# A change to a kernel

A Trainium2 kernel in raw Bass. Each change is traced through the code before it is run; then its result is given, and at the end why.

## The inputs

From the reference program:

~~~python
kernel_name = 'mk_seq_preln_d1_jaxref_r4_f5af25'
~~~

The reference program's inputs, by name, type and shape:

~~~text
L0_attn_x: float32 [4, 1024, 256]
L0_attn_w_qkv: float32 [256, 3072]
L0_attn_w_conv: float32 [16, 1, 13, 1]
L0_attn_w_fc: float32 [1024, 256]
L0_attn_b_fc: float32 [256]
L0_ffn_router_w: float32 [8, 256]
L0_ffn_w_gate: float32 [8, 512, 256]
L0_ffn_w_up: float32 [8, 512, 256]
L0_ffn_w_down: float32 [8, 256, 512]
~~~

## The kernel

This version passes the check below. Parts that the changes do not touch are left out, as marked.

~~~python
import math
from contextlib import ExitStack
import concourse.bass as bass
from concourse import mybir
F32 = mybir.dt.float32
I32 = mybir.dt.int32
U32 = mybir.dt.uint32
ALU = mybir.AluOpType
ACT = mybir.ActivationFunctionType
AX = mybir.AxisListType.X
P = 128
B, N, D = 4, 1024, 256
H, DH, M = 16, 64, 64
INNER = H * DH
J = H // 2
KD = D // P
RT = N // P
ITERS = 6
# ... lines 19 to 24 left out
NQ = B * J
# ... lines 26 to 49 left out
NP2 = NQ // 2
# ... lines 51 to 93 left out
def last_bank(n):
    return 2 if n == 4 * ITERS - 1 else 4 + 2 * (n % 2)
# ... lines 96 to 106 left out
    def __init__(self, eng, sem):
        self.eng, self.sem, self.base, self.n = eng, sem, 0, 0
    def step(self, ins):
        ins.then_inc(self.sem, 1)
        self.n += 1
    def sync(self):
        self.eng.wait_ge(self.sem, self.base + self.n)
    def link(self, ins):
        self.step(ins)
        self.sync()
    def enter(self, i, per_turn):
        self.start, self.per_turn, self.n0 = self.base + self.n, per_turn, self.n
        self.base, self.n = self.start + i * per_turn, 0
    def leave(self, turns):
        assert self.n == self.per_turn, (self.n, self.per_turn)
        self.base, self.n = self.start + turns * self.per_turn, 0
def layer(nc, x, w_qkv, wq_t, wk_t, conv_band, w_fc, b_fc, router_t, w_gu, w_down, out):
    with ExitStack() as ctx:
        def sb(name, words):
            return ctx.enter_context(nc.sbuf_tensor(name, [P, words], F32))
        def sem(name):
            return ctx.enter_context(nc.semaphore(name))
        def dram(name, shape):
            return nc.dram_tensor(name, shape, F32, kind="Internal").ap()
        xnt_d = dram("xnt_d", (B, P, KD * PADN))
        xs_d = dram("xs_d", (ZROW + P, ROW))
        mem = sb("mem", 50500)
        def at(start, words):
            return mem[:, start:start + words]
# ... lines 136 to 148 stand in the diff
        xm_at = 4 * SQ + 3 * KD * PADN
        xm = at(xm_at, KD * B * M).rearrange("p (k c) -> p k c", k=KD)
        lead_at = xm_at + KD * B * M
        stats = at(lead_at, B * RT * 6).rearrange("p (b t c) -> p b t c", b=B, t=RT)
        mv = at(lead_at + B * RT * 6, B * RT * 2).rearrange("p (b t c) -> p b t c", b=B, t=RT)
        ve, rs, nb, tmp = (at(lead_at + B * RT * (8 + i), B * RT).rearrange("p (b t) -> p b t", b=B) for i in range(4))
        assert lead_at + B * RT * 12 <= 6 * SQ
        pmx = at(xm_at, 2 * 2 * P).rearrange("p (t c) -> p t c", t=2)
        psum = at(xm_at + 2 * 2 * P, 2 * 2 * P).rearrange("p (t c) -> p t c", t=2)
        sums = at(xm_at + 4 * 2 * P, 2 * 2 * P).rearrange("p (u c) -> p u c", u=2)
# ... lines 159 to 165 stand in the diff
        o = 9 * SQ
        o += KD * PADN
        wqt = at(o, J * D).rearrange("p (j c) -> p j c", j=J); o += J * D
        wkt = at(o, J * D).rearrange("p (j c) -> p j c", j=J)
        wk_at = o
        o += J * D
        wv = at(o, KD * INNER).rearrange("p (k c) -> p k c", k=KD)
        o += KD * INNER
        wfc = at(o, J * D).rearrange("p (j c) -> p j c", j=J)
        e3s = [at(a, RT * 2 * P).rearrange("p (t c) -> p t c", t=RT) for a in (o, SQ, wk_at, o + J * D)]
        ro = o + J * D + 2 * INNER
        def routing(*dims):
            nonlocal ro
            words = math.prod(dims)
            ro += words
            names = "abc"[:len(dims)]
            return at(ro - words, words).rearrange(f"p ({' '.join(names)}) -> p {' '.join(names)}",
                                                   **dict(zip(names[1:], dims[1:])))
        ab, t1, t2, hot, pos = (routing(G, E) for _ in range(5))
        gap, gap_exp, one_hot, cnt, both = (routing(2, G, E) for _ in range(5))
        top = routing(2, G)
        first_e = routing(G)[:, :]
        weight, slot = routing(2, G), routing(2, G)
        assert ro <= 50496
        o += J * D
        ex = at(o, 2 * INNER).rearrange("p (u c) -> p u c", u=2); o += 2 * INNER
        wts = at(o, 8 * M).rearrange("p (u s c) -> p u s c", u=2, s=4)
        utb = at(o, KD * 2 * P).rearrange("p (k c) -> p k c", k=KD)
        o += RT * P + KD * P
        assert o <= 50500
        xbs = [at(a, RT * D).rearrange("p (t c) -> p t c", t=RT) for a in (0, HQ, 9 * SQ + KD * PADN + 3 * J * D,
# ... lines 197 to 199 left out
        pm = at(2 * SQ, NQ * D).rearrange("p (b j c) -> p b j c", b=B, j=J)
# ... lines 201 to 205 left out
        xr = at(8 * SQ + HQ, XR * D).rearrange("p (u c) -> p u c", u=XR)
        x1t = at(8 * SQ + HQ + XR * D, G * KD * P).rearrange("p (v k c) -> p v k c", v=G, k=KD)
        assert HQ + XR * D + G * KD * P <= SQ
# ... lines 209 to 237 left out
        eye1, eye_shift, eye_quad = (eyes[:, i * M:(i + 1) * M] for i in range(3))
        tri = sb("tri", P)
        ones = sb("ones", P)
# ... lines 241 to 247 left out
        zz = small[:, 192:200]
# ... lines 249 to 253 left out
        r3 = small[:, 440:448]
# ... lines 255 to 259 left out
        before = small[:, 248:312].rearrange("p (e f) -> p e f", e=E)
        mx2, sm2s, ri2 = (small[:, 288 + 32 * i:320 + 32 * i] for i in range(3))
# ... lines 262 to 270 left out
        def bank(i, n=1):
            return ps[:, i * 512:(i + n) * 512]
        S = {}
        def s(name):
            if name not in S:
                S[name] = sem(name)
            return S[name]
        def wait_alone(eng, name, count):
            eng.wait_ge(s(name), count)
            eng.sem_inc(s("passed"), 1)
# ... lines 281 to 288 left out
        def _(sp):
# ... lines 290 to 314 left out
            def first_rows():
                sp.wait_ge(s("c2_sim"), 3 * CT)
                sp.wait_ge(s("d_early"), 1)
                e = sp.value_load(early[0:1, 0:1].bitcast(I32), min_val=0, max_val=E - 1)
                sp.dma_start(wgu_e, w_gu[bass.ds(e, 1)].rearrange("o k p g f -> p (o k) g f")).then_inc(s("e_w_in"), 16)
                for u in range(2):
                    for v in range(G):
                        sp.wait_ge(s(f"d_sc{u}{v}"), 32 * sent_before(EARLY + 1, u, v))
                r = sp.value_load(early[0:1, 1:2].bitcast(I32), min_val=0, max_val=(E - 1) * REGION)
                sp.dma_start(xs_e, xs_d[bass.ds(r, EROWS), :].rearrange("(u p) c -> p u c", p=P)).then_inc(s("e_xs_in"), 16)
            sp.wait_ge(s("c1_ut"), NP2 - 3)
            sp.dma_start(wfc, w_fc.rearrange("(j p) c -> p j c", p=P)).then_inc(s("w_in"), 16)
            sp.wait_ge(s("c1_sim"), 2 * NP2)
# ... lines 328 to 332 left out
            sp.wait_ge(s("p_wt_mm"), NQ // 4)
# ... lines 334 to 336 left out
            for i in range(QT + 4):
# ... lines 338 to 352 left out
                if i == PLACED[EARLY] + 2:
                    first_rows()
# ... lines 355 to 391 left out
        def _(pool):
# ... lines 393 to 406 left out
            ch.link(pool.tensor_tensor(eye1, ident[:, 0:M], ident[:, M:P], ALU.add))
            for eye, c in ((eye_shift, 3.5), (eye_quad, 2.75)):
                ch.link(pool.tensor_scalar(eye, eye1, c, 0.0, ALU.mult, ALU.add))
            ch.link(pool.memset(ones[:, :], 1.0))
            ch.link(pool.memset(validf[:, :], 1.0))
            ch.link(pool.affine_select(out=tri[:, :], in_=ones[:, :], compare_op=ALU.is_gt, fill=0.0,
                                       base=0, pattern=[[1, P]], channel_multiplier=-1))
            ch.link(pool.affine_select(out=validf[:, 0:1], in_=validf[:, 0:1], compare_op=ALU.is_ge, fill=0.0,
                                       base=-HALO, pattern=[[0, 1]], channel_multiplier=1))
            ch.link(pool.affine_select(out=validf[:, 1:2], in_=validf[:, 1:2], compare_op=ALU.is_ge, fill=0.0,
                                       base=LAST + HALO - 1, pattern=[[0, 1]], channel_multiplier=-1))
            ch.link(pool.memset(shift[:, :], 0.0))
            ch.link(pool.affine_select(out=shift[:, :], in_=shift[:, :], compare_op=ALU.not_equal, fill=1.0,
                                       base=-HALO, pattern=[[-1, TO]], channel_multiplier=1))
            ch.link(pool.iota(ecol.bitcast(I32), pattern=[[1, E]], base=-E, channel_multiplier=0))
            ch.link(pool.iota(ebase.bitcast(I32), pattern=[[REGION, E]], base=0, channel_multiplier=0))
            ch.link(pool.iota(t_tau[:, :].bitcast(I32), pattern=[[1, TAB]], base=0, channel_multiplier=0))
            ch.link(pool.memset(upto, 1.0))
            ch.link(pool.affine_select(out=upto, in_=upto, compare_op=ALU.is_ge, fill=0.0,
                                       base=0, pattern=[[1, E], [-1, E]], channel_multiplier=0))
            ch.link(pool.iota(tokid.bitcast(I32), pattern=[[P, G], [0, 2]], base=0, channel_multiplier=1))
            ch.link(pool.memset(pad[:, :], 0.0))
            ch.link(pool.iota(pad[:, D + 1:D + 2].bitcast(I32), pattern=[[0, 1]], base=2 * TOK, channel_multiplier=1))
            pool.sem_inc(s("consts"), 1)
            for b in range(B):
                pool.wait_ge(s("a_guess"), b + 1)
                r, w = rs[:, b], tmp[:, b]
                for _ in range(3):
                    ch.link(pool.tensor_tensor(w, r, r, ALU.mult))
                    ch.link(pool.tensor_tensor(w, w, ve[:, b], ALU.mult))
                    ch.link(pool.tensor_scalar(w, w, -0.5, 1.5, ALU.mult, ALU.add))
                    ch.link(pool.tensor_tensor(r, r, w, ALU.mult))
                ch.link(pool.tensor_tensor(w, mv[:, b, :, 0], r, ALU.mult))
# ... lines 440 to 451 stand in the diff
            for c in range(2):
                for q in range(2):
                    ch.link(pool.iota(xd[:, :, :, c, D + 2 + q].bitcast(I32), pattern=[[0, 2], [0, G]], base=0 if c == q else 2 * TOK,
                                      channel_multiplier=0))
            pool.tensor_tensor(band, band, shift[:, :].unsqueeze(1).to_broadcast([P, H, TO]), ALU.add)\
                .then_inc(s("band_ok"), 1)
            pool.wait_ge(s("bfc_in"), 16)
            def weigh(q):
                u = q % 2
                pool.wait_ge(s("c2_rinv"), q + 1)
                if q >= 2:
                    pool.wait_ge(s("c2_conv"), q - 1)
                pool.tensor_tensor(a1[:, u], ex[:, u].rearrange("p (h c) -> p h c", h=H),
                                   ri[:, 16 * u:16 * u + 16].unsqueeze(2).to_broadcast([P, H, M]),
                                   ALU.mult).then_inc(s("c2_a1"), 1)
            def add_bias(m):
                pool.wait_ge(s(f"c2_xr_in{m % XR}"), 16 * (m // XR + 1))
                pool.tensor_tensor(xr[:, m % XR], xr[:, m % XR], bfc, ALU.add).then_inc(s("c2_xrb"), 1)
            def scatter(g, v):
                m, (u, v) = GROUPS[g][0] + v, (HOME[g][0], HOME[g][1] + v)
                wait_alone(pool, "c2_norm", m + 1)
                wait_alone(pool, "d_meta", g + 1)
                for c in range(2):
                    pool.indirect_dma_start(
                        out=xs_d, out_offset=bass.IndirectOffsetOnAxis(ap=idx[:, u, v, c:c + 1].bitcast(U32), axis=0),
                        in_=xd[:, u, v, c], in_offset=None).then_inc(s(f"d_sc{u}{v}"), 16)
            def sent_at(g, h):
                i = PLACED[g] + (h if g < LATE else 0)
                return i + 1 if QT <= i <= QT + 1 else i
# ... lines 481 to 514 left out
        def _(act):
            act.wait_ge(s("a_consts"), 1)
            act.activation(zz[:, 6:7], ident[:, 0:1], ACT.Identity, bias=ident[:, 1:2], scale=ident[:, 2:3])
            def normalise(b):
                act.wait_ge(s("a_rs"), b + 1)
                for t in ACT_ROWS[b]:
                    act.activation(xna[:, b, t], xbs[b][:, t], ACT.Identity, bias=nb[:, b, t:t + 1], scale=rs[:, b, t:t + 1])\
                       .then_inc(s("a_xn_act"), 1)
            def columns_out(b):
                for n, ts in enumerate(CHUNKS):
# ... lines 525 to 527 left out
                    for k in range(KD):
# ... lines 529 to 532 left out
                        act.activation(xnts[b][:, k, at_:at_ + P * len(ts)].rearrange("p (t c) -> p t c", t=len(ts)),
                                       product[:, :, 0:P], ACT.Copy).then_inc(s("a_xnt"), 1)
                        lm = M * b + RT * ts[0]
                        act.activation(xm[:, k, lm:lm + RT * len(ts)].rearrange("p (t c) -> p t c", t=len(ts)),
                                       product[:, :, P:P + RT], ACT.Copy).then_inc(s("a_xnt"), 1)
                if b >= 1:
                    act.wait_ge(s("a_xnt"), 12 * (b + 1) - (2 * KD if b == B - 1 else 0))
                    act.dma_start(xnt_d[b].rearrange("p (k n) -> p k n", k=KD), xnts[b]).then_inc(s("a_xnt_out"), 16)
            for b in range(B):
                normalise(b)
                columns_out(b)
            for j in range(J):
                act.wait_ge(s("b_lm"), 2 * j + 1)
                act.activation(q_p[:, j], bank(2 * j % 8)[:, 0:B * M], ACT.Copy, scale=DH ** -0.5 / (N // M))\
                   .then_inc(s("b_q"), 1)
            for n in range(2 * KD * 2):
                k, j = n // 4, 2 * (n % 4)
                act.wait_ge(s("c1_g3mm"), n + 1)
                for i in range(2):
                    act.activation(g3[:, :, k, 2 * (j + i)], bank(2 * (n % 4))[:, 256 * i:256 * i + 256].rearrange("p (b c) -> p b c", b=B),
                                   ACT.Copy).then_inc(s("c1_g3a"), 1)
            def c1_raw(p):
                m, h = p // 2, p % 2
                act.wait_ge(s("c1_sim"), p + 1)
                if m >= 4:
                    act.wait_ge(s("c1_ut"), m - 3)
                act.activation(e3s[m % 4][:, 4 * h:4 * h + 4], bank(2 * h, 2).rearrange("p (t c) -> p t c", t=4), ACT.Copy)\
                   .then_inc(s("c1_raw"), 1)
            def c1_exp(m):
                act.wait_ge(s("c1_sub"), m + 1)
                act.activation(e3s[m % 4], e3s[m % 4], ACT.Exp).then_inc(s("c1_exp"), 1)
            def c1_tokens_out(m):
                act.wait_ge(s("c1_ut"), m + 1)
                if m >= 1:
                    act.wait_ge(s("c1_v3mm"), m)
                act.activation(utb, bank(6).rearrange("p (k c) -> p k c", k=KD), ACT.Copy).then_inc(s("c1_utb"), 1)
# ... lines 569 to 574 stand in the diff
                    act.wait_ge(s("i_second"), n - 1)
                product = bank(2 * (n % 2), 2).rearrange("p (q c) -> p q c", q=8)
                for c in (0, M):
                    act.activation(mw[:, n % 2, :, c:c + M], product[:, :, c:c + M], ACT.Copy, scale=0.25).then_inc(s("i_mw"), 1)
            c1_raw(0)
            c1_raw(1)
            c1_raw(2)
            sim2_exp(0)
            sim2_exp(1)
            c1_raw(3)
            c1_raw(4)
            c1_exp(0)
            c1_raw(5)
            c1_exp(1)
            for m in range(1, NP2):
                c1_tokens_out(m - 1)
                if m + 1 < NP2:
                    c1_exp(m + 1)
                if m + 2 < NP2:
                    c1_raw(2 * m + 4)
# ... lines 595 to 617 stand in the diff
                act.wait_ge(s("c2_g1mm"), n + 1)
                for i in range(2):
                    act.activation(g1[:, :, k, 2 * (j + i)], bank(6)[:, 256 * i:256 * i + 256].rearrange("p (b c) -> p b c", b=B),
                                   ACT.Copy, scale=DH ** -0.5).then_inc(s("c2_g1a"), 1)
            act.wait_ge(s("a_xnt_out"), 16 * (B - 1))
            g1_even_heads(0)
            values_out(0)
            values_out(1)
            for g in range(1, NQ // 4):
                if g < NQ // 4 - 1:
                    values_out(g + 1)
                g1_even_heads(g)
            def norm_rows(g, v):
                m, (u, v) = GROUPS[g][0] + v, (HOME[g][0], HOME[g][1] + v)
                act.wait_ge(s("c2_rs"), g + 1)
                if sent_before(g, u, v):
                    act.wait_ge(s(f"d_sc{u}{v}"), 32 * sent_before(g, u, v))
                act.activation(xd[:, u, v, :, 0:D], x1[:, m % X1].unsqueeze(1).to_broadcast([P, 2, D]), ACT.Identity,
                               bias=nbg[:, u, v:v + 1], scale=rsg[:, u, v:v + 1]).then_inc(s("c2_norm"), 1)
            def norm_columns(g, h):
                act.wait_ge(s("c2_tp"), PAIRS[g] + h + 1)
                if g >= 1:
                    act.wait_ge(s("c2_lgmm"), LOGITS[g])
                act.activation(x1t[:, 2 * h:2 * h + 2], bank(7).rearrange("p (v k c) -> p v k c", v=2, k=KD), ACT.Copy)\
                   .then_inc(s("c2_x1t"), 1)
            def conv_out(q):
                t = q % CT
                rows = TO if t < CT - 1 else LAST
                act.wait_ge(s("c2_conv"), q + 1)
# ... lines 647 to 651 left out
                act.activation(cvt[:, :, at_:at_ + first], product[:, :, 0:first], ACT.Copy).then_inc(s("c2_cvt"), 1)
                if first < rows:
                    act.activation(cvt[:, :, 0:rows - first], product[:, :, first:rows], ACT.Copy).then_inc(s("c2_cvt"), 1)
# ... lines 655 to 657 left out
            def gap_exponentials(g):
                n = GROUPS[g][1]
                act.wait_ge(s("d_hot"), g + 1)
                act.activation(gap_exp[:, :, 0:n], gap[:, :, 0:n], ACT.Exp, scale=-1.0).then_inc(s("d_exp"), 1)
            def rows_transposed(a):
# ... lines 663 to 666 left out
                act.activation(xst[:, a % 2, :, 0:n * P], bank(7)[:, 0:KD * n * P].rearrange("p (k c) -> p k c", k=KD), ACT.Copy)\
# ... lines 668 to 673 left out
            def later_down_weights(a):
                if ORDER[a] == 0:
                    act.wait_ge(s("d_rest"), 2)
                for q in range(1, Q):
# ... lines 678 to 680 left out
                    act.activation(w_d_c[:, q - 1], w_d_s[:, e], ACT.Copy).then_inc(s("m_quad"), 1)
            def inner_columns(n):
# ... lines 683 to 686 left out
                act.activation(hidt, bank(5).rearrange("p (f c) -> p f c", f=4), ACT.Copy).then_inc(s("m_quad"), 1)
# ... lines 688 to 728 left out
        def _(dve):
# ... lines 730 to 781 left out
                ch.link(dve.tensor_tensor(pmx, pmx, e3[:, 6:8], ALU.max))
                dve.tensor_tensor(pmx[:, 0], pmx[:, 0], pmx[:, 1], ALU.max).then_inc(s("c1_mx"), 1)
            def c1_column_max(m):
                u = 2 * (m % 2)
                dve.wait_ge(s("c1_mtp"), m + 1)
                dve.tensor_reduce(mx[:, u:u + 2], bank(4)[:, 0:2 * P].rearrange("p (u t) -> p u t", u=2), AX, ALU.max)\
                   .then_inc(s("c1_col"), 1)
            def c1_less_max(m):
                e3 = e3s[m % 4]
                dve.wait_ge(s("c1_bc"), m + 1)
                dve.tensor_tensor(e3, e3, bank(5)[:, 0:2 * P].unsqueeze(1).to_broadcast([P, RT, 2 * P]), ALU.subtract)\
                   .then_inc(s("c1_sub"), 1)
            def c1_sums(m):
                dve.wait_ge(s("c1_exp"), m + 1)
                if m >= 2:
                    dve.wait_ge(s("c1_stp"), m - 1)
                e3 = e3s[m % 4]
                ch.link(dve.tensor_tensor(psum, e3[:, 0:2], e3[:, 2:4], ALU.add))
                ch.link(dve.tensor_tensor(psum, psum, e3[:, 4:6], ALU.add))
                ch.link(dve.tensor_tensor(psum, psum, e3[:, 6:8], ALU.add))
                dve.tensor_tensor(sums[:, m % 2], psum[:, 0], psum[:, 1], ALU.add).then_inc(s("c1_sum"), 1)
            def c1_inverse_sums(m):
                u = 2 * (m % 2)
                dve.wait_ge(s("c1_stp"), m + 1)
                ch.link(dve.tensor_reduce(s3[:, u:u + 2], bank(4)[:, 2 * P:4 * P].rearrange("p (u t) -> p u t", u=2), AX, ALU.add))
                dve.reciprocal(r3[:, u:u + 2], s3[:, u:u + 2]).then_inc(s("c1_r3"), 1)
            def c1_values(m):
                u = 2 * (m % 2)
                dve.wait_ge(s("c1_r3"), m + 1)
# ... lines 811 to 817 stand in the diff
                dve.wait_ge(s("b_sim2"), b + 1)
                pg = bank(6 + b % 2).rearrange("p (q c) -> p q c", q=J)
                ch.link(dve.tensor_reduce(mx2[:, sl], pg, AX, ALU.max))
                dve.tensor_tensor(sm2[:, sl], pg, mx2[:, sl].unsqueeze(2).to_broadcast([P, J, M]), ALU.subtract)\
                   .then_inc(s("b_sub"), 1)
            def sim2_weigh(b):
                sl = slice(J * b, J * b + J)
                dve.wait_ge(s("b_exp"), b + 1)
                ch.link(dve.tensor_reduce(sm2s[:, sl], sm2[:, sl], AX, ALU.add))
# ... lines 827 to 837 stand in the diff
            sim2_less_max(1)
            c1_column_max(0)
            c1_first_max(1)
            c1_max(1)
            c1_less_max(0)
            c1_column_max(1)
            c1_first_max(2)
            sim2_weigh(0)
            c1_max(2)
            c1_less_max(1)
            c1_column_max(2)
            c1_sums(0)
            sim2_weigh(1)
            c1_sums(1)
            for m in range(1, NP2):
                if m + 1 < NP2:
                    c1_less_max(m + 1)
                if m == 2:
                    sim2_less_max(2)
# ... lines 857 to 869 stand in the diff
                    c1_max(m + 2)
                    c1_column_max(m + 2)
                if m == 2:
                    sim2_weigh(2)
                    sim2_weigh(3)
                if m + 1 < NP2:
                    c1_sums(m + 1)
                if m == 4:
# ... lines 878 to 888 stand in the diff
                    dve.reciprocal(zz[:, 1:2], zz[:, 0:1]).then_inc(s("b_scale"), 1)
            c1_inverse_sums(NP2 - 1)
            def quadratic(n):
                dve.wait_ge(s("i_mw"), 2 * n + 1)
                if n >= 2:
                    dve.wait_ge(s("i_second"), n - 1)
                dve.scalar_tensor_tensor(out=quad[:, n % 2], in0=mw[:, n % 2, :, 0:M], scalar=4.0,
                                         in1=eye_quad.unsqueeze(1).to_broadcast([P, 8, M]),
                                         op0=ALU.mult, op1=ALU.add).then_inc(s("i_quad"), 1)
            def next_values(n):
                gs = slice(8 * (n % 4), 8 * (n % 4) + 8)
                dve.wait_ge(s("i_second"), n + 1)
                c = 0 if n < 4 * (ITERS - 1) else M
                to, product = yu[:, gs, c:2 * M], bank(last_bank(n), 2).rearrange("p (q c) -> p q c", q=8)[:, :, c:2 * M]
                dve.scalar_tensor_tensor(out=to, in0=to, scalar=27.0 / 32, in1=product, op0=ALU.mult, op1=ALU.subtract)\
                   .then_inc(s("i_yu"), 1)
            quadratic(0)
            quadratic(1)
            c1_values(NP2 - 1)
            next_values(0)
            for n in range(2, 4 * ITERS):
                quadratic(n)
                next_values(n - 1)
            def g1_odd_heads(n):
                k, j = n // 4, 2 * (n % 4)
                dve.wait_ge(s("c2_g1mm"), n + 1)
                for i in range(2):
                    dve.tensor_scalar(g1[:, :, k, 2 * (j + i) + 1], bank(7)[:, 256 * i:256 * i + 256].rearrange("p (b c) -> p b c", b=B),
                                      DH ** -0.5, None, ALU.mult).then_inc(s("c2_g1b"), 1)
            dve.wait_ge(s("a_xnt_out"), 16 * (B - 1))
            g1_odd_heads(0)
            next_values(4 * ITERS - 1)
            for g in range(NQ // 4):
# ... lines 922 to 974 left out
            def choices(g):
# ... lines 976 to 983 left out
                for c in range(2):
# ... lines 985 to 988 left out
                    ch.link(dve.tensor_reduce(top[:, c, 0:n], lg, AX, ALU.max))
# ... lines 990 to 992 left out
                    ch.link(dve.tensor_reduce(first_e[:, 0:n], t1[:, 0:n], AX, ALU.min))
                    ch.link(dve.tensor_tensor(one_hot[:, c, 0:n], bc(first_e[:, 0:n]), ec(ecol), ALU.is_equal))
                dve.tensor_tensor(hot[:, 0:n], one_hot[:, 0, 0:n], one_hot[:, 1, 0:n], ALU.add).then_inc(s("d_hot"), 1)
            def slots(g):
# ... lines 997 to 1003 left out
                ch.link(dve.tensor_reduce(w, t, AX, ALU.add))
# ... lines 1005 to 1017 left out
                ch.link(dve.tensor_reduce(slot[:, :, 0:n], t, AX, ALU.add))
                dve.tensor_copy(idx[:, u, v0:v0 + n].rearrange("p v c -> p c v").bitcast(I32), slot[:, :, 0:n])\
                   .then_inc(s("d_meta"), 1)
            def less_max(q):
# ... lines 1022 to 1024 left out
                ch.link(dve.tensor_reduce(m, sc, AX, ALU.max))
# ... lines 1026 to 1029 left out
            def inverse_sums(q):
# ... lines 1031 to 1033 left out
                ch.link(dve.tensor_reduce(sums, ex[:, u].rearrange("p (h c) -> p h c", h=H), AX, ALU.add))
# ... lines 1035 to 1042 left out
            def choose_early():
                ch.link(dve.tensor_tensor(n_e, run[:, :], ebase, ALU.subtract))
                ch.link(dve.tensor_reduce(tc[:, 0:1], n_e, AX, ALU.max))
                ch.link(dve.scalar_tensor_tensor(out=te, in0=n_e, scalar=tc[:, 0:1], in1=ecol, op0=ALU.is_equal, op1=ALU.mult))
                ch.link(dve.tensor_reduce(tc[:, 0:1], te, AX, ALU.min))
# ... lines 1048 to 1060 left out
            def whole_items(up, shift):
# ... lines 1062 to 1065 left out
                ch.link(dve.tensor_reduce(ends, before, AX, ALU.add))
                ch.link(dve.tensor_tensor(te, ends, nt, ALU.subtract))
            def table(rows, eid, row, done):
# ... lines 1069 to 1072 left out
                ch.step(dve.tensor_reduce(eid[:, :], ge, AX, ALU.add))
                ch.link(dve.tensor_tensor(part, ge, tec(delta), ALU.mult))
                ch.link(dve.tensor_reduce(row[:, :], part, AX, ALU.add))
# ... lines 1076 to 1078 left out
                dve.tensor_scalar(row[:, :].bitcast(I32), row[:, :], tc[:, 0:1], float(ZROW), ALU.add, ALU.min)\
                   .then_inc(s(done), 1)
# ... lines 1081 to 1182 left out
        def _(pe):
            pe.wait_ge(s("a_consts"), 1)
            idt = ident
            halves = (slice(0, M), slice(M, P))
# ... lines 1187 to 1212 left out
            for n in range(2 * KD * 2):
# ... lines 1214 to 1220 left out
                for i in range(2):
                    for h, r in enumerate(halves):
# ... lines 1223 to 1260 left out
                    mm = pe.transpose(bank(4)[:, (2 + u) * P:(3 + u) * P], sums[:, m % 2, u * P:(u + 1) * P], idt)
                mm.then_inc(s("c1_stp"), 1)
            def c1_ut(m, k):
                b = 2 * m // J
                if k == 0:
                    pe.wait_ge(s("c1_exp"), m + 1)
                    if m >= 1:
                        pe.wait_ge(s("c1_utb"), m)
                for t in range(RT):
                    mm = pe.matmul(bank(6)[:, k * 2 * P:(k + 1) * 2 * P], xna[:, b, t, k * P:(k + 1) * P], e3s[m % 4][:, t],
                                   start=(t == 0), stop=(t == RT - 1))
                if k == KD - 1:
                    mm.then_inc(s("c1_ut"), 1)
            def c1_v3(m):
                if m == 0:
                    pe.wait_ge(s("w_v_in"), 16)
                pe.wait_ge(s("c1_utb"), m + 1)
                if m >= 1:
                    pe.wait_ge(s("c1_v3"), 2 * m)
                for u in range(2):
                    j = (2 * m + u) % J
                    for k in range(KD):
                        for h, r in enumerate(halves):
                            mm = pe.matmul(bank(7)[r, u * M:(u + 1) * M], utb[:, k, u * P + h * M:u * P + (h + 1) * M],
                                           wv[:, k, j * P + h * M:j * P + (h + 1) * M], start=(k == 0), stop=(k == KD - 1))
                mm.then_inc(s("c1_v3mm"), 1)
            def sim2(b):
                for j in range(J):
                    for r in halves:
# ... lines 1290 to 1301 stand in the diff
            def crossed(h, i):
                return halves[(h + i // 4) % 2]
            def first(n):
                for i in spread:
                    q = 8 * (n % 4) + i
                    for h in range(2):
                        mm = pe.matmul(bank(2 * (n % 2), 2)[crossed(h, i), i * 2 * M:(i + 1) * 2 * M], less[halves[h], q],
                                       yu[halves[h], q], start=True, stop=True)
                mm.then_inc(s("i_first"), 1)
            def second(n):
                for i in spread:
                    for h in range(2):
                        mm = pe.matmul(bank(4 + 2 * (n % 2), 2)[crossed(h, i), i * 2 * M:(i + 1) * 2 * M], quad[halves[h], n % 2, i],
                                       mw[halves[h], n % 2, i], start=True, stop=True)
                mm.then_inc(s("i_second"), 1)
# ... lines 1317 to 1323 stand in the diff
                                       mw[halves[h], n % 2, i, M:2 * M], start=True, stop=True)
                mm.then_inc(s("i_second"), 1)
            def turn(n, done):
                wait_alone(pe, "i_less", done + n + 2)
# ... lines 1328 to 1334 stand in the diff
                pe.wait_ge(s("c1_g3a"), 2 * (5 + p))
                pe.wait_ge(s("c1_g3b"), 2 * (5 + p))
                c1_sim(p)
            pe.wait_ge(s("c1_g3a"), 4 * KD * 2)
            pe.wait_ge(s("c1_g3b"), 4 * KD * 2)
            sim2(0)
            sim2(1)
            c1_sim(2)
            c1_max_columns(0)
            c1_sim(3)
            c1_max_rows(0)
            c1_sim(4)
            c1_max_columns(1)
            c1_sim(5)
            c1_max_rows(1)
            pe.wait_ge(s("b_sub"), 2)
            c1_ut(0, 0)
            c1_max_columns(2)
            c1_ut(0, 1)
            for m in range(1, NP2):
                more, last = m + 2 < NP2, m >= NP2 - 2
                if m + 1 < NP2 and m != 2:
# ... lines 1357 to 1385 stand in the diff
                c1_ut(m, 0)
                if more and m > 1:
                    c1_max_columns(m + 2)
                if m == NP2 - 2:
                    c1_sum_columns(m - 1)
# ... lines 1391 to 1400 stand in the diff
                    c1_max_columns(m + 2)
            pe.wait_ge(s("c1_r3"), NP2)
            pe.wait_ge(s("i_mw"), 2)
            pe.wait_ge(s("i_quad"), 1)
            second(0)
# ... lines 1406 to 1415 stand in the diff
                for n in range(4, 8):
                    turn(n, 4 * it)
            for n in range(4 * (ITERS - 1), 4 * ITERS - 1):
                first_ready(n + 1)
                first(n + 1)
# ... lines 1421 to 1433 stand in the diff
                if n >= 1:
                    pe.wait_ge(s("c2_g1a"), 2 * n)
                    pe.wait_ge(s("c2_g1b"), 2 * n)
                for i in range(2):
                    for h, r in enumerate(halves):
# ... lines 1439 to 1445 stand in the diff
            for g in range(NQ // 4):
                if g < NQ // 4 - 1:
                    landmark_values(g + 1)
                if g >= 1:
# ... lines 1450 to 1456 stand in the diff
                    q = 4 * g + i
                    to = bank(4 - 2 * (g % 2) + i % 2)[:, i // 2 * D:(i // 2 + 1) * D]
                    for h, r in enumerate(halves):
                        mm = pe.matmul(to[halves[(h + i) % 2]], wts[r, g % 2, i], wfc[r, q % J], start=True, stop=True)
                mm.then_inc(s("p_mm"), 1)
            pe.wait_ge(s("c2_g1a"), NQ // 2)
            pe.wait_ge(s("c2_g1b"), NQ // 2)
            def c2_sim(q):
                b, t, u = q // CT, q % CT, q % 2
                if t == 0 and b >= 1:
                    pe.wait_ge(s(f"c2_xnt_in{b % 2}"), 16 * ((b + 1) // 2))
                if q >= 2:
                    pe.wait_ge(s("c2_sub"), q - 1)
                for half in range(2):
                    for k in range(KD):
                        mm = pe.matmul(bank(2 * u + half), xnt2[b % 2][:, k, TO * t:TO * t + P],
                                       g1c[:, b, k, 512 * half:512 * half + 512], start=(k == 0), stop=(k == KD - 1))
                mm.then_inc(s("c2_sim"), 1)
            def c2_tp(g, h):
                (u, v0), k_ = HOME[g], PAIRS[g] + h
                pe.wait_ge(s("c2_norm"), GROUPS[g][0] + 2 * h + 2)
                if k_ >= 1:
                    pe.wait_ge(s("c2_x1t"), k_)
                if h == 0 and g >= 1:
                    pe.wait_ge(s("c2_lg"), min(g, LATE))
                for v in range(2):
                    for k in range(KD):
                        mm = pe.transpose(bank(7)[:, (KD * v + k) * P:(KD * v + k + 1) * P], xd[:, u, v0 + 2 * h + v, 0, k * P:(k + 1) * P], idt)
                mm.then_inc(s("c2_tp"), 1)
# ... lines 1486 to 1527 left out
            def c2_counts(g):
                n = GROUPS[g][1]
                pe.wait_ge(s("d_hot"), g + 1)
                for r, rows_of in enumerate((tri, ones)):
# ... lines 1532 to 1535 left out
            def token_step(i):
                if i == 1:
                    pe.wait_ge(s("p_pm"), NQ // 4)
# ... lines 1539 to 1737 left out
~~~

## The check

Each version is built for the chip and then run in the instruction-level simulator with its race detector on. The run must end, and the outputs must be finite and agree with the reference within bounds. A version can fail by a data race, a semaphore race, a deadlock, NaN or inf, wrong values, a read of memory that it has not written, or a refusal by the build. The simulator fills memory that was never written with NaN and refuses most reads of bytes that still belong to an earlier tile.

## Change 1, to the kernel above

~~~diff
--- before.py
+++ after.py
@@ -136,13 +136,11 @@
         SQ = NQ * P
         HQ = NQ * M
         zt = at(0, HQ).rearrange("p (q c) -> p q c", q=NQ)
-        zf = at(HQ, HQ).rearrange("p (q c) -> p q c", q=NQ)
         yu = at(SQ, 2 * HQ).rearrange("p (q c) -> p q c", q=NQ)
         y_of, u_of = yu[:, :, 0:M], yu[:, :, M:2 * M]
         mw = at(2 * SQ, 2 * 16 * M).rearrange("p (u q c) -> p u q c", u=2, q=8)
         quad = at(2 * SQ + HQ, 2 * 8 * M).rearrange("p (u q c) -> p u q c", u=2, q=8)
         less = at(3 * SQ, HQ).rearrange("p (q c) -> p q c", q=NQ)
-        att = zf
         xna = at(2 * SQ, B * RT * D).rearrange("p (b t c) -> p b t c", b=B, t=RT)
         xnts = [at(a, KD * PADN).rearrange("p (k n) -> p k n", k=KD)
                 for a in (9 * SQ, 4 * SQ, 4 * SQ + KD * PADN, 4 * SQ + 2 * KD * PADN)]
@@ -159,7 +157,7 @@
         assert xm_at + 6 * 2 * P <= 6 * SQ
         q_p = at(6 * SQ, HQ).rearrange("p (j c) -> p j c", j=J)
         k_p = at(6 * SQ + HQ, HQ).rearrange("p (j c) -> p j c", j=J)
-        v3_low = at(6 * SQ, HQ // 2).rearrange("p (q c) -> p q c", q=NQ // 2)
+        v3 = at(6 * SQ, HQ).rearrange("p (q c) -> p q c", q=NQ)
         g3 = at(7 * SQ, B * KD * INNER).rearrange("p (b k h c) -> p b k h c", b=B, k=KD, h=H)
         g3c = at(7 * SQ, B * KD * INNER).rearrange("p (b k c) -> p b k c", b=B, k=KD)
         sm2 = at(SQ + HQ, HQ).rearrange("p (q c) -> p q c", q=NQ)
@@ -440,12 +438,12 @@
                 pool.tensor_scalar(nb[:, b], w, -1.0, 0.0, ALU.mult, ALU.add).then_inc(s("a_rs"), 1)
             pool.wait_ge(s("b_sums"), 2)
             pool.partition_all_reduce(zz[:, 2:4], zz[:, 0:2], P, bass.bass_isa.ReduceOp.max).then_inc(s("b_gmax"), 1)
-            pool.wait_ge(s("c1_ut"), NP2 - 2)
-            pool.wait_ge(s("c1_v3"), NQ // 2)
-            pool.tensor_scalar(u_of[:, 0:NQ // 2], v3_low, 1.0, 0.0, ALU.mult, ALU.add).then_inc(s("i_u0"), 1)
             for n in range(4 * ITERS):
                 gs = slice(8 * (n % 4), 8 * (n % 4) + 8)
-                pool.wait_ge(s("i_yu"), n + 1)
+                if n < 4:
+                    pool.wait_ge(s("i_y0"), n + 1)
+                else:
+                    pool.wait_ge(s("i_yu"), n - 3)
                 pool.tensor_tensor(less[:, gs], y_of[:, gs], eye_shift.unsqueeze(1).to_broadcast([P, 8, M]), ALU.subtract)\
                     .then_inc(s("i_less"), 1)
             pool.wait_ge(s("band_in"), 16)
@@ -569,6 +567,15 @@
             def sim2_exp(b):
                 act.wait_ge(s("b_sub"), b + 1)
                 act.activation(sm2[:, J * b:J * b + J], sm2[:, J * b:J * b + J], ACT.Exp).then_inc(s("b_exp"), 1)
+            def first_values(g):
+                act.wait_ge(s("b_scale"), 1)
+                act.wait_ge(s("i_y0mm"), g + 1)
+                act.activation(y_of[:, 8 * g:8 * g + 8], bank(g).rearrange("p (q c) -> p q c", q=8), ACT.Identity,
+                               scale=zz[:, 1:2]).then_inc(s("i_y0"), 1)
+            def first_rows(g):
+                act.wait_ge(s("i_u0mm"), g + 1)
+                act.activation(u_of[:, 8 * g:8 * g + 8], bank(g).rearrange("p (q c) -> p q c", q=8), ACT.Identity,
+                               scale=zz[:, 1:2]).then_inc(s("i_u0"), 1)
             def products_out(n):
                 act.wait_ge(s("i_first"), n + 1)
                 if n >= 2:
@@ -595,23 +602,25 @@
                 if m == 2:
                     sim2_exp(2)
                     sim2_exp(3)
-                if m in (4, 5):
-                    b = 2 * (m - 4)
-                    act.wait_ge(s("b_at_tp"), b + 1)
-                    act.activation(att[:, J * b:J * b + J], bank(6).rearrange("p (q c) -> p q c", q=J), ACT.Copy)\
-                       .then_inc(s("b_at_act"), 1)
                 if m + 2 < NP2:
                     c1_raw(2 * m + 5)
+                if m == NP2 - 2:
+                    for g in range(4):
+                        first_values(g)
+            for g in range(3):
+                first_rows(g)
             products_out(0)
             products_out(1)
             c1_tokens_out(NP2 - 1)
-            for n in range(2, 4 * ITERS):
+            products_out(2)
+            first_rows(3)
+            for n in range(3, 4 * ITERS):
                 products_out(n)
             def values_out(g):
                 act.wait_ge(s("p_wt_mm"), g + 1)
                 if g >= 2:
                     act.wait_ge(s("p_mm"), g - 1)
-                act.activation(wts[:, g % 2], bank(g % 2)[:, 0:4 * M].rearrange("p (s c) -> p s c", s=4), ACT.Identity, scale=zz[:, 1:2])\
+                act.activation(wts[:, g % 2], bank(g % 2)[:, 0:4 * M].rearrange("p (s c) -> p s c", s=4), ACT.Copy)\
                    .then_inc(s("p_wt"), 1)
             def g1_even_heads(n):
                 k, j = n // 4, 2 * (n % 4)
@@ -811,7 +820,7 @@
                 dve.wait_ge(s("c1_v3mm"), m + 1)
                 for i in range(2):
                     n = 2 * m + i
-                    dve.tensor_scalar(v3_low[:, n] if n < NQ // 2 else u_of[:, n], bank(7)[:, i * M:(i + 1) * M], r3[:, u + i:u + i + 1], None, ALU.mult)\
+                    dve.tensor_scalar(v3[:, n], bank(7)[:, i * M:(i + 1) * M], r3[:, u + i:u + i + 1], None, ALU.mult)\
                        .then_inc(s("c1_v3"), 1)
             def sim2_less_max(b):
                 sl = slice(J * b, J * b + J)
@@ -827,11 +836,6 @@
                 ch.link(dve.reciprocal(ri2[:, sl], sm2s[:, sl]))
                 dve.tensor_tensor(zt[:, sl], sm2[:, sl], ri2[:, sl].unsqueeze(2).to_broadcast([P, J, M]),
                                   ALU.mult).then_inc(s("b_a"), 1)
-            def first_values(g):
-                dve.wait_ge(s("b_scale"), 1)
-                dve.wait_ge(s("i_y0mm"), g + 1)
-                dve.tensor_scalar(y_of[:, 8 * g:8 * g + 8], bank(g).rearrange("p (q c) -> p q c", q=8), zz[:, 1:2], None, ALU.mult)\
-                   .then_inc(s("i_yu"), 1)
             c1_first_max(0)
             c1_max(0)
             sim2_less_max(0)
@@ -857,13 +861,9 @@
                     sim2_less_max(3)
                 if m + 2 < NP2:
                     c1_first_max(m + 2)
-                if m in (4, 5):
-                    b = 2 * (m - 4) + 1
-                    dve.wait_ge(s("b_at_tp"), b + 1)
-                    dve.tensor_copy(att[:, J * b:J * b + J], bank(7).rearrange("p (q c) -> p q c", q=J)).then_inc(s("b_at_dve"), 1)
-                if m == NP2 - 1:
-                    for g in range(4):
-                        first_values(g)
+                if m == 4:
+                    dve.wait_ge(s("b_cols"), 1)
+                    dve.tensor_reduce(zz[:, 1:2], bank(7)[:, 0:NQ], AX, ALU.max).then_inc(s("b_sums"), 1)
                 c1_inverse_sums(m - 1)
                 c1_values(m - 1)
                 if m + 2 < NP2:
@@ -878,11 +878,6 @@
                     dve.wait_ge(s("b_a"), B)
                     ch.link(dve.tensor_reduce(mx2, zt, AX, ALU.add))
                     dve.tensor_reduce(zz[:, 0:1], mx2, AX, ALU.max).then_inc(s("b_sums"), 1)
-                if m == 6:
-                    dve.wait_ge(s("b_at_dve"), 2)
-                    dve.wait_ge(s("b_at_act"), 2)
-                    ch.link(dve.tensor_reduce(sm2s, att, AX, ALU.add))
-                    dve.tensor_reduce(zz[:, 1:2], sm2s, AX, ALU.max).then_inc(s("b_sums"), 1)
                 if m == 9:
                     dve.wait_ge(s("b_gmax"), 1)
                     ch.link(dve.tensor_tensor(zz[:, 0:1], zz[:, 2:3], zz[:, 3:4], ALU.mult))
@@ -1290,12 +1285,23 @@
                         mm = pe.matmul(bank(6 + b % 2)[r, j * M:(j + 1) * M], q_p[r, j, M * b:M * b + M], k_p[r, j, M * b:M * b + M],
                                        start=True, stop=True)
                 mm.then_inc(s("b_sim2"), 1)
-            def a_transposed(b):
-                pe.wait_ge(s("b_a"), b + 1)
-                for j in range(J):
+            def column_sums():
+                pe.wait_ge(s("b_a"), B)
+                for q in range(NQ):
                     for r in halves:
-                        mm = pe.matmul(bank(6 + b % 2)[r, j * M:(j + 1) * M], zt[r, J * b + j], eye1[r], start=True, stop=True)
-                mm.then_inc(s("b_at_tp"), 1)
+                        mm = pe.matmul(bank(7)[r, q:q + 1], zt[r, q], ones[r, 0:1], start=True, stop=True)
+                mm.then_inc(s("b_cols"), 1)
+            def first_square(g):
+                for i in range(8):
+                    for r in halves:
+                        mm = pe.matmul(bank(g)[r, i * M:(i + 1) * M], zt[r, 8 * g + i], zt[r, 8 * g + i], start=True, stop=True)
+                mm.then_inc(s("i_y0mm"), 1)
+            def first_rows(g):
+                pe.wait_ge(s("c1_v3"), 8 * g + 8)
+                for i in range(8):
+                    for r in halves:
+                        mm = pe.matmul(bank(g)[r, i * M:(i + 1) * M], zt[r, 8 * g + i], v3[r, 8 * g + i], start=True, stop=True)
+                mm.then_inc(s("i_u0mm"), 1)
             def first_ready(n):
                 pe.wait_ge(s("i_less"), n + 1)
             spread = [i // 2 + 4 * (i % 2) for i in range(8)]
@@ -1317,7 +1323,7 @@
             def last_second(n):
                 pe.wait_ge(s("i_mw"), 2 * n + 2)
                 pe.wait_ge(s("i_quad"), n + 1)
-                pe.wait_ge(s("i_yu"), n + 3)
+                pe.wait_ge(s("i_yu"), n - 1)
                 for i in spread:
                     for h in range(2):
                         mm = pe.matmul(bank(last_bank(n), 2)[crossed(h, i), (2 * i + 1) * M:(2 * i + 2) * M], quad[halves[h], n % 2, i],
@@ -1328,7 +1334,7 @@
                 first(n + 1)
                 wait_alone(pe, "i_mw", 2 * done + 2 * n + 2)
                 wait_alone(pe, "i_quad", done + n + 1)
-                wait_alone(pe, "i_yu", done + n + 3)
+                wait_alone(pe, "i_yu", done + n - 1)
                 second(n)
             pe.wait_ge(s("consts"), 1)
             for p in range(2):
@@ -1357,29 +1363,29 @@
                     c1_max_rows(m + 1)
                 if more:
                     c1_sim(2 * m + 4, m + 1 if m == 2 else None)
-                if m in (2, 4, 5):
+                if m == 2:
                     pe.wait_ge(s("c1_utb"), m)
+                if m in (2, 4):
                     pe.wait_ge(s("c1_v3"), 2 * m - 2)
                 if m == 2:
                     sim2(2)
                     sim2(3)
-                if m in (4, 5):
-                    a_transposed(2 * m - 8)
-                    a_transposed(2 * m - 7)
+                if m == 4:
+                    column_sums()
                 if more:
                     c1_sim(2 * m + 5)
                 if m == 2:
                     pe.wait_ge(s("b_sub"), B)
-                if m in (4, 5):
-                    pe.wait_ge(s("b_at_act"), m - 3)
-                    pe.wait_ge(s("b_at_dve"), m - 3)
-                if m == NP2 - 1:
+                if m == 4:
+                    pe.wait_ge(s("b_sums"), 1)
+                if m == NP2 - 2:
                     pe.wait_ge(s("c1_raw"), 2 * NP2)
                     for g in range(4):
-                        for i in range(8):
-                            for r in halves:
-                                mm = pe.matmul(bank(g)[r, i * M:(i + 1) * M], att[r, 8 * g + i], att[r, 8 * g + i], start=True, stop=True)
-                        mm.then_inc(s("i_y0mm"), 1)
+                        first_square(g)
+                if m == NP2 - 1:
+                    pe.wait_ge(s("i_y0"), 4)
+                    for g in range(3):
+                        first_rows(g)
                 if m != NP2 - 2:
                     c1_sum_columns(m - 1)
                     c1_v3(m - 1)
@@ -1391,10 +1397,9 @@
                     c1_v3(m - 1)
                 if m == NP2 - 1:
                     c1_sum_columns(m)
-                    pe.wait_ge(s("i_u0"), 1)
                     for n in range(2):
+                        pe.wait_ge(s("i_u0"), n + 2)
                         first_ready(n)
-                        pe.wait_ge(s("i_yu"), 2 * n + 2)
                         first(n)
                 c1_ut(m, 1)
                 if m == 1:
@@ -1406,10 +1411,11 @@
             c1_v3(NP2 - 1)
             first_ready(2)
             first(2)
-            pe.wait_ge(s("c1_v3"), NQ)
             pe.wait_ge(s("i_mw"), 4)
+            first_rows(3)
             pe.wait_ge(s("i_quad"), 2)
             second(1)
+            pe.wait_ge(s("i_u0"), 4)
             turn(2, 0)
             turn(3, 0)
             with pe.Fori(0, ITERS - 2) as it:
@@ -1421,13 +1427,13 @@
                 last_second(n)
             pe.wait_ge(s("w_in"), 16 * 3)
             def landmark_values(g):
-                pe.wait_ge(s("i_yu"), 4 * ITERS + g // 2 + 1)
+                pe.wait_ge(s("i_yu"), 4 * (ITERS - 1) + g // 2 + 1)
                 if g >= 2:
                     pe.wait_ge(s("p_wt"), g - 1)
                 for i in range(4):
                     q = 4 * g + i
                     for r in halves:
-                        mm = pe.matmul(bank(g % 2)[r, i * M:(i + 1) * M], u_of[r, q], zt[r, q], start=True, stop=True)
+                        mm = pe.matmul(bank(g % 2)[r, i * M:(i + 1) * M], u_of[r, q], eye1[r], start=True, stop=True)
                 mm.then_inc(s("p_wt_mm"), 1)
             def g1_round(n):
                 k, j = n // 4, 2 * (n % 4)
@@ -1439,7 +1445,7 @@
                         mm = pe.matmul(bank(6 + h)[:, 256 * i:256 * i + 256], wqt[r, j + i, k * P:(k + 1) * P],
                                        k_p[r, j + i], start=True, stop=True)
                 mm.then_inc(s("c2_g1mm"), 1)
-            pe.wait_ge(s("i_yu"), 4 * ITERS + 2)
+            pe.wait_ge(s("i_yu"), 4 * ITERS - 2)
             g1_round(0)
             landmark_values(0)
             last_second(4 * ITERS - 1)
@@ -1450,7 +1456,7 @@
                     g1_round(g)
                 pe.wait_ge(s("p_wt"), g + 1)
                 if g < 2:
-                    pe.wait_ge(s("i_yu"), 4 * ITERS + 3 + g)
+                    pe.wait_ge(s("i_yu"), 4 * ITERS - 1 + g)
                 if g >= 2:
                     pe.wait_ge(s("p_pm"), g - 1)
                 for i in range(4):
~~~

### Trace

1. Hunks in order.
- `zf`/`att` (HQ..2HQ) go.
- `v3_low` (1024 words at 6*SQ) becomes `v3` (2048 words, all of `q_p`).
- Pool: the u0 copy goes; `i_less` waits `i_y0` for n<4, then `i_yu` n-3.
- ACT: adds `first_values`, `first_rows` (banks 0..3 into `yu`); att copies go; `products_out(2)` and `first_rows(3)` are placed by hand; `values_out` loses its scale.
- DVE: `c1_values` writes `v3`; `first_values` goes; at m==4 a reduce of bank 7 into `zz[:,1:2]`; the m==6 reduce goes.
- PE: `column_sums` (bank 7), `first_square`, `first_rows`; `i_yu` constants drop by 4; `landmark_values` uses `eye1`.

2. Algebra. With A = `zt` and s = the scale, the old code had att = A^T, y0 = att.T@att·s = A·A^T·s, u0 = V, and weights u.T@zt·s, the transpose of s·A^T·p(Y)V. The new y0 = zt.T@zt·s = s·A^T·A and u0 = s·A^T·V, with weights u.T@I. Since Z0·p(A·Z0) = p(Z0·A)·Z0, the results are equal. Y stays symmetric, so `less` and `quad` still serve as lhsT. The scale enters once, in u0, and `values_out` with `ACT.Copy` is consistent. `eye1[r]` is a 64x64 identity in each half, since it is ident's left plus right columns.

3. Column sums. `pe.matmul(bank(7)[r, q:q+1], zt[r, q], ones[r, 0:1])` gives 64x1 per half, 32 columns in all, with start and stop. Each column is complete in one matmul, so clearing the bank's bits loses nothing. `ones` is written by Pool before `consts`, which PE waited on. PE waits `b_a` >= 4. Is bank 7 free? At m=4 PE waits `c1_v3` >= 6, so values 0..2 are read, and v3(3) is issued later. DVE waits `b_cols`, reduces and increments `b_sums` to 1; PE waits for 1 before `c1_v3(3)`. The second increment comes later from the same DVE stream, after a link, so value 1 can only mean the bank-7 read. Pool's wait for 2 covers both zz columns.

4. Does m=4 block? PE needs `c1_v3` 6 (DVE m=3) and sim(12), whose bank needs raw(10) from ACT m=3. DVE less_max(5) and first_max(6) need the max rows and sim(12), both ahead of `column_sums` in PE. No cycle. The dropped `c1_utb` wait guarded bank 6, which is no longer touched there.

5. SBUF of y0. SQ=4096, HQ=2048. `yu` is 4096..8192; `e3s[1]` is 4096..6144; `sm2` is 6144..8192. `first_values` now runs at ACT m=14. The last user of `e3s[1]` is m=13. PE reads: `c1_tokens_out(13)` on ACT waits `c1_ut` >= 14. DVE reads: could `c1_sums(13)` still be running? `c1_exp(15)`, earlier in ACT m=14, waits `c1_sub` >= 16; `c1_less_max(15)` is in DVE m=14, while `c1_sums(13)` ran in DVE m=12 with its e3 reads linked. Ordered. `sm2` reads end before `b_a`, which PE saw before `i_y0mm`.

6. PSUM of y0. PE waits `c1_raw` >= 32 before banks 0..3; raw(31) is in ACT m=13. `zt` is ready from step 3. ACT waits `b_scale` (DVE m=9) and `i_y0mm`. PE m=14 needs only c1_max_rows(15) and that raw count before the squares, while ACT's `c1_exp(15)` needs those same rows; no cycle.

7. `less` at 3*SQ covers xna b=2, read by c1_ut for m 8..11. Pool now writes it after `i_y0`, hence after `c1_ut` 14. Closed. `mw` and `quad` overlie b=0 and b=1, also finished.

8. `v3` over `q_p`. values(0) writes offsets 0..128 (j=0, b=0,1), whose sim2(0), sim2(1) reads precede it. values(1) writes 128..256 at DVE m=2, after `sim2_less_max(2)` and `(3)` waited on `b_sim2`. The rest come after sim2(3). Readers are PE `first_rows(g)`, waiting `c1_v3` >= 8g+8: 8, 16, 24, 32. Other occupants of 6*SQ+1024..2048 late in the kernel stand in lines left out; the printed ones show none.

9. u0 at m=15. PE waits `i_y0` 4, so banks are read, then writes banks 0,1,2. ACT copies them. `first(0)` (banks 0,1) waits `i_u0` 2; `first(1)` (banks 2,3) waits 3, and bank 3 was freed by `i_y0`. yu groups 0 and 1 are therefore whole, and `less` is covered by `first_ready`. `first(2)` reads group 2, already at 3; its banks were freed by `i_mw` 2.

10. Group 3. PE: `i_mw` 4 frees banks 2,3; `first_rows(3)` waits `c1_v3` 32 and writes bank 3. ACT: `products_out(2)` needs `i_first` 3 and `i_second` 1, both earlier in PE, then copies bank 3. DVE: quadratic(0), quadratic(1) need `i_mw` 1 and 3, then values(15) gives 32. ACT `c1_tokens_out(15)` comes before products_out(2) and PE c1_v3(15) before first(2). No cycle. `second(1)` writes banks 6,7: bank 7 read by `c1_v3` 32, bank 6 by `c1_utb` 16. `turn(2,0)` follows `i_u0` 4, so first(3) may overwrite bank 3 and read group 3.

11. Counts. next_values(n) yields `i_yu` n+1. Pool at n=4 waits 1 and at n=23 waits 20: group n-4 is updated. second(2) waits 1, so banks 4,5 were read by next_values(0). In the Fori, done+n-1 with n=4, it=0 is 3: next_values(2), right parity. last_second(23) waits 22, next_values(21). Landmark g waits 21+g//2, at g=7 is 24. g1_round waits 22 before banks 6,7, and `i_yu` 23+g before banks 4 and 2 pairs: g=0 gives 23, g=1 gives 24. All equal the old values less four.

12. WAR on `yu`: next_values(0) follows second(0), which follows `i_less` 1 and first(0). DVE sees ACT's u0 through PE's `i_u0` waits.

13. Legality: ACT reads fp32 PSUM with a [P,1] scale; Pool touches SBUF only; PE outputs start at partition 0 or 64. `first_rows` on SP, ACT and PE are separate local functions.

14. Weighing: no fault is found. The riskiest new access is ACT's early write of `y_of` over `e3s[1]`; `act.wait_ge(s("c1_ut"), m + 1)` in `c1_tokens_out(13)` closes it for PE, and the `c1_sub` wait in `c1_exp(15)` for DVE. A remaining doubt is an unseen tenant of the larger `v3`. The forecast is a pass.

Verdict before the run: it passes the check (chance of passing: 87 in 100).

### Result

The version passed the check. It also gave the right result on a Trainium2 chip.

## Why change 1 passed

A near version deadlocked:

~~~text
DeadlockException: Deadlock detected!
simulate(): machine quiescent with 60 timeline(s) still parked — deadlock:
  core 0 I-1477: parked on SemWait { wait: SyncWait { sync_type: semaphore, id: 177, ant_name: Some("i_yu"), wait_mode: sem_ge_imm, wait_value: Some(1), wait_reg: None }, receive_overhead_ns: 35 }
  core 0 I-2766: parked on SemWait { wait: SyncWait { sync_type: semaphore, id: 205, ant_name: Some("i_u0mm"), wait_mode: sem_ge_imm, wait_value: Some(2), wait_reg: None }, receive_overhead_ns: 8 }
[cut]
~~~

From that version to this one:

~~~diff
--- before.py
+++ after.py
@@ -1298,5 +1298,5 @@
                 mm.then_inc(s("i_y0mm"), 1)
             def first_rows(g):
-                pe.wait_ge(s("c1_v3"), 16 * g + 16)
+                pe.wait_ge(s("c1_v3"), 8 * g + 8)
                 for i in range(8):
                     for r in halves:
~~~

The fragile place is the new wait inside PE's `first_rows`, `pe.wait_ge(s("c1_v3"), 8 * g + 8)`. Each `c1_values(m)` increments `c1_v3` twice, so all 16 trips give 32.

At `m == NP2 - 1` PE issues `first_rows` for g = 0, 1, 2 before `c1_v3(14)` and `c1_v3(15)`. Only `c1_values(0)` to `c1_values(13)` can have run by then, which caps the count at 28. The printed waits ask for 8, 16 and 24, so all three are reachable. Group 3 needs 32 and is issued after `c1_v3(NP2 - 1)`.

The near version had `16 * g + 16`. Group 0 asks for 16 and passes. Group 1 asks for 32 while the count cannot pass 28, because the missing products stand behind that wait in PE's own stream. Its message fits: one instruction is parked on `i_u0mm` >= 2, which is ACT's `first_rows(1)`, and one on `i_yu` >= 1, likely Pool's wait at n = 4. The PE wait itself is not in the uncut lines. Group 2 would have asked for 48, above the final 32.

The deciding rule comes from the code: a wait must be met by increments whose producers do not stand behind it. The version also gave the right result on the chip.

The trace in hindsight. The forecast was right. Steps 8 to 10 carried it: step 8 gives the thresholds 8, 16, 24, 32, and step 10 places group 3 after `c1_v3(15)`.

There is one gap. Step 9 goes through banks and `i_u0` for groups 0 to 2 but never sets 24 against the 28 reachable before `c1_v3(14)`. That is the margin the near version broke.

Step 8 rested partly on left-out lines for other tenants of the larger `v3`. The pass shows no clash on the simulated run and a right result on the chip.

To carry over. When a new matmul group waits on a count whose producers depend on later matmuls of the same PE stream, compute the highest count reachable before that wait and compare it with every group's threshold, not only with the final total.
